# Linear attention followed by a shared expert and top-two routed experts

A Trainium2 kernel in raw Bass, and a series of changes to it. Each change is traced through the code, then its result is given.

The kernel walks eight batches of 512 tokens through layer norms, linear attention with a per-head state, and an expert feed-forward whose shared expert sits in weight slot 0. Every compute engine follows the same step list (`ORDER`, `LAST_ORDER`, `TAIL`), so attention for one batch interleaves with feed-forward chunks ("G", "H", "D") of the batch before. Weights and activations are split into fp16 high and low halves. PE multiplies them into PSUM, ScalarE makes SiLU and the high halves, Vector makes products and low halves, and Pool computes roots, gathers and scatters. All order comes from counting semaphores and from the in-order queue of each engine. After the tail, slots 1 to 8 serve the routed tiles, and a last pass normalises and adds the result.

## The inputs

The reference program's inputs, by name, type and shape:

~~~text
L0_attn_x: float32 [8, 512, 256]
L0_attn_Wqkv_w: float32 [768, 256]
L0_attn_Wqkv_b: float32 [768]
L0_attn_gn_w: float32 [256]
L0_attn_gn_b: float32 [256]
L0_attn_out_w: float32 [256, 256]
L0_attn_out_b: float32 [256]
L0_ffn_gate_w: float32 [8, 256]
L0_ffn_expert_gate: float32 [8, 704, 256]
L0_ffn_expert_up: float32 [8, 704, 256]
L0_ffn_expert_down: float32 [8, 256, 704]
L0_ffn_shared_gate: float32 [704, 256]
L0_ffn_shared_up: float32 [704, 256]
L0_ffn_shared_down: float32 [256, 704]
~~~

## The kernel

This version passes the check below. Parts that the changes do not touch are left out, as marked.

~~~python
from contextlib import ExitStack
import concourse.bass as bass
from concourse import mybir
F32 = mybir.dt.float32
F16 = mybir.dt.float16
I32 = mybir.dt.int32
BF16 = mybir.dt.bfloat16
ALU = mybir.AluOpType
ACT = mybir.ActivationFunctionType
AX = mybir.AxisListType
P = 128
B, S, D = 8, 512, 256
HD = 8
TOK = B * S
NT = S // P
KD = D // P
E = 8
F = 704
FC = 6
GU = 2 * F
GJ = GU // P
TW = 256
TT = TW // P
NTILE = 2 * TOK // TW + E - 1
NCOL = NTILE * TT
NTB = TOK // P
EPS = 1e-5
X_SCALE = 2.0 ** 11
SLOT_GU = 2 * KD * GU
SLOT_DN = FC * 2 * D
NSLOT = E + 1
ORDER = [("G", 0), ("ln1_stats",), ("H", 0), ("ctx",), ("G", 1), ("ctx_out",), ("channel_stats",), ("H", 1), ("G", 2), ("group_mean",), ("H", 2),
# ... lines 33 to 39 left out
FIRST_HALF = ("ln1_stats", "ln1_apply", "turn1", "turn1_out", "q", "q_out", "kv", "kv_out", "state", "state_out")
LAST_ORDER = [("G", 0), ("ctx",), ("H", 0), ("route_probs", 0), ("ctx_out",), ("G", 1), ("channel_stats",), ("H", 1), ("G", 2), ("group_mean",),
# ... lines 42 to 47 left out
TAIL = [("G", 0), ("G", 1), ("H", 0), ("H", 1), ("G", 2), ("D", 0), ("route_top1", 1), ("H", 2), ("route_top2", 1), ("D", 1), ("prep_max", 0),
# ... lines 49 to 55 left out
KV_USES = [10, 11, 12, 13]
NA = 3
USES_FIRST = [TURN1, TURN1 + 1, QU, QU + 1] + KV_USES + [STATE]
USES_SECOND = [CTX, CTX + 1, GMEAN, GVAR, OUT, OUT + 1, TURN2, TURN2 + 1, LOGIT]
TERMS = [(k, hw, hx) for k in range(KD) for hw, hx in ((0, 0), (0, 1), (1, 0))]
def uses(b):
    first = USES_FIRST if not isinstance(b, int) or b < B - 1 else []
    second = USES_SECOND if not isinstance(b, int) or b >= 0 else []
    return sorted(first + second)
def build(nc, x_in, gu_in, dn_in, wqkv_in, wout_in, cols_in, rows_in, out):
    xf = x_in.rearrange("b s d -> (b s) d")
    of = out.rearrange("b s d -> (b s) d")
    with ExitStack() as ctx:
        def sb(name, cols, dt=F32, parts=P):
            return ctx.enter_context(nc.sbuf_tensor(name, [parts, cols], dt))
        def sem(name):
            return ctx.enter_context(nc.semaphore(name))
        xn2_d = nc.dram_tensor("xn2_d", (TOK, D + E), F32, kind="Internal").ap()
        x2_d = nc.dram_tensor("x2_d", (TOK, D), F32, kind="Internal").ap()
        acc_d = nc.dram_tensor("acc_d", (TOK + P, D), F32, kind="Internal").ap()
# ... lines 76 to 131 left out
        def rt(n):
            return attw[:, 256 * n:256 * n + 256]
        r_p, r_t, r_o1, r_o2, r_m, r_c, r_s, r_x = (rt(n) for n in range(8))
        PART = ((0, NTB - NT), (NTB - NT, NTB))
        def part_of(a, n, per=E):
            return a[:, PART[n][0] * per:PART[n][1] * per]
        OHB = 4
# ... lines 139 to 146 left out
        GB = 4
        NGRP = B // GB
        y_rows = wdn[:, 0:B * 2048].bitcast(F32).rearrange("p (n t d) -> p n t d", n=B, t=NT)
        x2_rows = wgu[:, 0:B * 2048].bitcast(F32).rearrange("p (n t d) -> p n t d", n=B, t=NT)
        def rows_of(arr, g, r):
            return arr[:, bass.ds(GB * g + r, 1)].rearrange("p n t d -> p (n t) d")
        ps = [ctx.enter_context(nc.psum_tensor(f"ps{i}", [P, 512], F32)) for i in range(8)]
# ... lines 154 to 188 left out
        ctxn_made = sem("ctxn_made")
        nmr_made = sem("nmr_made")
        o_scaled = sem("o_scaled")
        xhl_made = sem("xhl_made")
        hi_x_made = sem("hi_x_made")
        logits_made = sem("logits_made")
        mx_made = sem("mx_made")
        diag_half = sem("diag_half")
        diag_made = sem("diag_made")
        max_spread = sem("max_spread")
        max_read = sem("max_read")
        scale_made = sem("scale_made")
        prep_hi = sem("prep_hi")
        prep_lo = sem("prep_lo")
        gu_done = sem("gu_done")
        silu_made = sem("silu_made")
        h_made = sem("h_made")
        hi_made = sem("hi_made")
        lo_made = sem("lo_made")
        dn_done = sem("dn_done")
        y_made = sem("y_made")
        y_stored = sem("y_stored")
        rt_link = sem("rt_link")
        diff_made = sem("diff_made")
        exp_made = sem("exp_made")
# ... lines 214 to 242 left out
        out_stored = sem("out_stored")
        def wait(eng, s, value):
            if not (isinstance(value, int) and value <= 0):
                eng.wait_ge(s, value)
        def slot_gu(slot, h, k, j, n=1):
            return wgu[:, bass.ds(slot * SLOT_GU + ((h * KD + k) * GJ + j) * P, n * P)]
        def slot_dn(slot, c, h):
            return wdn[:, bass.ds(slot * SLOT_DN + (h * FC + c) * D, D)]
        def piece_of(slot, h, n):
            if n < KD:
                at = slot * SLOT_GU + (h * KD + n) * GU
                return wgu[:, at:at + GU]
            at = slot * SLOT_DN + (h * FC + (n - KD) * FC // 2) * D
            return wdn[:, at:at + FC // 2 * D]
        def staged(gu, dn, n):
            return gu[:, n * GU:(n + 1) * GU] if n < KD else dn[:, (n - KD) * FC // 2 * D:(n - KD + 1) * FC // 2 * D]
        def scale_of(slot, n, lo=0, hi=P):
            return sc[lo:hi, bass.ds(slot * 4 + n, 1)]
        def passed(eng):
            eng.sem_inc(wait_passed, 1)
        READ = {LOGIT: (logits_made, 1, 1), STATE: (state_made, 1, 1), GMEAN: (gmean_made, 1, 1), GVAR: (gvar_made, 1, 1)}
# ... lines 264 to 266 left out
        def y_bank(u, tt):
            return (y_ps, att_ps)[u][tt][:, 0:D]
        def att_bank(n):
            return att_ps[n % NA]
        def bank_ready(pe, b, n):
# ... lines 272 to 276 left out
            s, per, count = READ[m]
            pe.wait_ge(s, (rnd + 1 if m in USES_FIRST else rnd) * per + count)
        def use_done(eng, b, n):
            before = 0 if isinstance(b, int) and b < 0 else len(USES_FIRST) + b * (len(USES_FIRST) + len(USES_SECOND))
            eng.wait_ge(att_done, before + uses(b).index(n) + 1)
        def steps(b):
            if isinstance(b, int) and b == B - 1:
                yield from LAST_ORDER
                return
            for step in ORDER:
                kind = step[0]
                if isinstance(b, int) and b < 0 and kind not in FIRST_HALF or isinstance(b, int) and b == 0 and kind in ("G", "D", "H"):
                    continue
                yield step
        def xg_ps(r):
            return ps[6 + r][:, :].rearrange("p (k s) -> p k s", k=KD)
        NG = 4
        block = ctx.enter_context(nc.Block())
        @block.sync
        def _(sp):
            def load_x(b):
                sp.dma_start(xn, xf[bass.ds(b * S, S), :].rearrange("(t p) d -> p t d", p=P)).then_inc(x_loaded, 16)
# ... lines 299 to 302 left out
            sp.dma_start(attw[:, 2048:2816], rows_in.rearrange("(o n) -> o n", o=1).to_broadcast([P, 3 * D])).then_inc(setup_loaded, 16)
            def load_stage(s, gu, dn):
                sp.dma_start(gu, gu_in[s]).then_inc(stage_loaded, 16)
                sp.dma_start(dn, dn_in[s]).then_inc(stage_loaded, 16)
            def stage_slot(s):
                sp.wait_ge(prep_lo, s * NG)
                load_stage(s, stg_gu, stg_dn)
            def batch(b):
                if not isinstance(b, int) or b > 0:
                    sp.wait_ge(xn2_stored, b * 16)
                    use_done(sp, b - 1, TURN2 + 1)
                sp.dma_start(xres, xf[bass.ds(b * S, S), :].rearrange("(t p) d -> p t d", p=P)).then_inc(xres_loaded, 16)
                sp.wait_ge(x2_made, b + 1)
                sp.dma_start(x2_d[bass.ds(b * S, S), :].rearrange("(t p) d -> p t d", p=P), xres).then_inc(x2_stored, 16)
                if not isinstance(b, int) or b > 0:
                    store_shared(2 * b - 2)
                sp.wait_ge(xn2_made, b + 1)
                sp.dma_start(xn2_d[bass.ds(b * S, S), 0:D].rearrange("(t p) d -> p t d", p=P), xres).then_inc(xn2_stored, 16)
                if not isinstance(b, int) or b < B - 1:
                    if not isinstance(b, int) or b < B - 2:
                        use_done(sp, b, STATE)
                        load_x(b + 2)
                    stage_slot(b + 1)
                if not isinstance(b, int) or b > 0:
                    store_shared(2 * b - 1)
            def store_shared(t):
                sp.wait_ge(y_made, (t + 3) * TT)
                sp.dma_start(acc_d[bass.ds(t * TW, TW), :].rearrange("(t p) d -> p t d", p=P),
                             ysb[:, :].rearrange("p (t d) -> p t d", t=TT)).then_inc(y_stored, 16)
# ... lines 332 to 341 left out
            sp.wait_ge(logits_made, B)
            sp.wait_ge(prep_lo, E * NG)
            load_stage(E, last_gu, last_dn)
            sp.wait_ge(comb_made, 2)
# ... lines 346 to 348 left out
            def load_rows(arr, src, loaded, flying):
                for n in range(B):
                    if n >= flying:
                        sp.wait_ge(loaded[(n - flying) % GB], 16 * ((n - flying) // GB + 1))
                    sp.dma_start(arr[:, n], src[n * S:(n + 1) * S, :].rearrange("(t p) d -> p t d", p=P)).then_inc(loaded[n % GB], 16)
# ... lines 354 to 363 left out
        def _(pool):
# ... lines 365 to 371 left out
            g.iota(iota_i, pattern=[[1, P]], base=0, channel_multiplier=0).then_inc(link_p, 1)
            pool.wait_ge(link_p, 7)
            g.affine_select(out=ident[:, :], in_=ident[:, :], compare_op=ALU.not_equal, fill=1.0, base=0,
                            pattern=[[-1, P]], channel_multiplier=1).then_inc(const_made, 1)
            g.affine_select(out=upper[:, :], in_=upper[:, :], compare_op=ALU.is_gt, fill=0.0, base=0,
                            pattern=[[1, P]], channel_multiplier=-1).then_inc(const_made, 1)
            m3 = mask[:, :].rearrange("p (h c) -> p h c", c=HD)
            g.affine_select(out=m3, in_=m3, compare_op=ALU.is_ge, fill=0.0, base=0,
                            pattern=[[-HD, P // HD], [0, HD]], channel_multiplier=1).then_inc(link_p, 1)
            pool.wait_ge(link_p, 8)
            g.affine_select(out=m3, in_=m3, compare_op=ALU.is_ge, fill=0.0, base=HD - 1,
                            pattern=[[HD, P // HD], [0, HD]], channel_multiplier=-1).then_inc(const_made, 1)
            g.tensor_copy(iota16[:, :], iota_i).then_inc(const_made, 1)
            g.iota(lohi_i[:, 0:NTB], pattern=[[P, NTB]], base=0, channel_multiplier=1).then_inc(link_p, 1)
            g.iota(posi[:, 0:E], pattern=[[-1, E]], base=E, channel_multiplier=0).then_inc(link_p, 1)
            pool.wait_ge(link_p, 10)
            g.tensor_copy(tokf[:, :], lohi_i[:, 0:NTB]).then_inc(const_made, 1)
            g.tensor_copy(rev[:, :], posi[:, 0:E]).then_inc(const_made, 1)
            def root(n, b, cols):
                pool.wait_ge(ve_made[n], b + 1)
                g.tensor_tensor(rstd[n][:, 0:cols], ve[n][:, 0:cols], mhalf[:, 0:cols], ALU.pow).then_inc(rstd_made[n], 1)
            def batch(b):
                for step in steps(b):
                    if step[0] == "ln1_stats":
                        root(LN1, b + 1, NT)
                    if step[0] == "ctx_norm":
                        root(GN, b, KD)
                    if step[0] == "lno_stats":
                        root(LNO, b, NT)
                    if step[0] == "x2":
                        root(LN2, b, NT)
            batch(-1)
            batch(0)
            for b in range(1, B):
                batch(b)
            for step in TAIL:
                if step[0] == "one_hots":
                    pool.wait_ge(remainders_made, 1)
                    for h in range(1, OHB):
                        j = OHB * step[1] + h
                        wait(pool, onehot_used, j - OHB + 1)
                        for m in range(2):
                            n = m * NTB + j
                            ins = g.tensor_scalar(oh_lo[:, h, m, :], iota16[:, :], lof[:, n:n + 1], None, ALU.is_equal)
                        ins.then_inc(onehot_lo_made, 1)
            pool.wait_ge(idx_made, 2)
            pool.wait_ge(xn2_stored, B * 16)
            pool.wait_ge(comb_stored, 16)
            def gather_x(i, r, first):
                if not first:
                    pool.wait_ge(xg_turned, i - 1)
                    pool.wait_ge(yw_made, i - 1)
                    pool.wait_ge(xg_loaded[r], 16 * (i - r))
                g.tensor_copy(idxc[:, 2 * r:2 * r + 2], idx[:, bass.ds(i * TT, TT)]).then_inc(idxc_made, 1)
                pool.wait_ge(idxc_made, i + 1)
                passed(pool)
                for t in range(TT):
                    g.indirect_dma_start(xg[:, r, t, :], None, xn2_d[:, :],
                                         bass.IndirectOffsetOnAxis(ap=idxc[:, 2 * r + t:2 * r + t + 1], axis=0)).then_inc(xg_loaded[r], 16)
            def scatter(i, r, ahead=True):
                pool.wait_ge(y_made, (2 * B + i + 3) * TT)
                g.tensor_copy(idxc[:, 4:6], idx_s[:, bass.ds(i * TT, TT)]).then_inc(idxs_made, 1)
                pool.wait_ge(idxs_made, i + 1)
                passed(pool)
                for t in range(TT):
                    g.indirect_dma_start(acc_d, bass.IndirectOffsetOnAxis(ap=idxc[:, 4 + t:5 + t], axis=0), ysb[:, t * D:(t + 1) * D], None,
                                         compute_op=ALU.add).then_inc(scattered, 16)
                    if t == 0 and ahead:
                        gather_x(i + 3, r, False)
                    pool.wait_ge(scattered, 16 * (TT * i + t + 1))
                    passed(pool)
                pool.sem_inc(y_added, 1)
            gather_x(0, 0, True)
            gather_x(1, 1, True)
            pool.wait_ge(y_stored, 16 * (2 * B + 1))
            pool.wait_ge(spare_rows, 16)
            gather_x(2, 0, False)
            with pool.Fori(0, (NTILE - 3) // 2) as pair:
# ... lines 450 to 453 left out
            with pool.Fori(0, NGRP) as k:
                for r in range(GB):
                    pool.wait_ge(x2_loaded[r], 16 * (k + 1))
                    pool.wait_ge(cmb_norm, NT * (GB * k + r + 1))
                    passed(pool)
                    g.tensor_tensor(rows_of(x2_rows, k, r), rows_of(x2_rows, k, r), rows_of(y_rows, k, r), ALU.add).then_inc(out_made, 1)
        @block.scalar
        def _(act):
# ... lines 462 to 467 left out
            for lo, hi in ((0, D), (D, 3 * D)):
                a.activation(wqkvT[:, 0, :, lo:hi], early[:, :, lo:hi], ACT.Copy, scale=colv[:, 6:7]).then_inc(w_hi_made, 1)
            act.wait_ge(setup_loaded, 48)
            def gate_up(t, c, slot):
                q = t * FC + c
                act.wait_ge(gu_done, q + 1)
                passed(act)
                if c < FC - 1:
                    a.activation(silu[:, c % 2 * TW:(c % 2 + 1) * TW], gu_ps[c % 2][:, 0:TW], ACT.Silu,
                                 scale=scale_of(slot, 0)).then_inc(silu_made, 1)
                else:
                    a.activation(silu[64:P, TW:2 * TW], gu_ps[1][0:64, 0:TW], ACT.Silu,
                                 scale=scale_of(slot, 0, 0, 64)).then_inc(silu_made, 1)
            def hidden_hi(t, c):
                q = t * FC + c
# ... lines 483 to 486 left out
                if c < FC - 1:
                    a.copy(o, h).then_inc(hi_made, 1)
                else:
                    a.copy(o[0:64], h[64:P])
                    a.copy(o[64:P], h[64:P]).then_inc(hi_made, 1)
            def y_out(t, u, slot, routed=None):
                act.wait_ge(dn_done, FC + (t + 1) * FC)
                if routed is None:
                    act.wait_ge(y_stored, 16 * (t + 1))
                else:
                    act.wait_ge(y_added, routed + 1)
                    act.wait_ge(yw_made, routed + 1)
                passed(act)
                for tt in range(TT):
                    by = scale_of(slot, 2) if routed is None else yw[:, TT * u + tt:TT * u + tt + 1]
                    ins = a.activation(ysb[:, tt * D:(tt + 1) * D], y_bank(u, tt), ACT.Copy, scale=by)
                    ins.then_inc(y_made, 1)
            def ffn_step(kind, n, t0, slot):
                t, c = t0 + n // FC, n % FC
                if kind == "H":
                    gate_up(t, c, slot)
                    if n > 0:
                        hidden_hi(t0 + (n - 1) // FC, (n - 1) % FC)
                    if n == 2 * FC - 1:
                        hidden_hi(t, c)
                elif kind == "D" and c == FC - 1:
                    y_out(t, 0, slot)
            def prep(s, n, gu, dn):
                act.wait_ge(scale_made, s + 1)
                wait(act, prep_lo, s * NG)
                a.activation(piece_of(s, 0, n), staged(gu, dn, n), ACT.Copy, scale=pw[:, 4 + n // KD:5 + n // KD]).then_inc(prep_hi, 1)
            def route_probs(n):
                act.wait_ge(diff_made, n + 1)
                a.activation(part_of(r_p, n), part_of(r_t, n), ACT.Exp).then_inc(exp_made, 1)
            def batch(b):
                for step in steps(b):
                    kind = step[0]
                    if kind in "GDH":
                        ffn_step(kind, step[1], 2 * b - 2, 0)
                    if kind == "route_probs":
                        route_probs(step[1])
                    if kind == "turn1_out":
                        for k in range(KD):
                            use_done(act, b, TURN1 + k)
                            a.activation(xq[:, 0, k, :], att_bank(TURN1 + k)[:, :], ACT.Copy, scale=X_SCALE).then_inc(xq_hi, 1)
                    if kind == "q_out":
                        for m in range(KD):
                            use_done(act, b, QU + m)
                            a.activation(qT[:, m, :], att_bank(QU + m)[:, :], ACT.Identity, bias=colv[:, m:m + 1],
                                         scale=colv[:, 7:8]).then_inc(q_made, 1)
                    if kind == "ctx_out":
                        for m in range(KD):
                            use_done(act, b, CTX + m)
                            a.copy(qT[:, m, :], att_bank(CTX + m)[:, :]).then_inc(ctx_made, 1)
                    if kind == "prep":
                        prep(b, step[1], stg_gu, stg_dn)
                    if kind == "lno_apply":
                        act.wait_ge(nmr_made, b + 1)
                        for t in range(NT):
                            a.activation(orow[:, t, :], orow[:, t, :], ACT.Identity, bias=nmr[:, t:t + 1], scale=rstd[LNO][:, t:t + 1]).then_inc(o_scaled, 1)
                    if kind == "turn2_out":
                        use_done(act, b, TURN2)
                        a.copy(xT[:, 0, :], att_bank(TURN2)[:, :]).then_inc(xT2a_made, 1)
                    if kind == "xhl":
                        act.wait_ge(xT2a_made, b + 1)
                        act.wait_ge(xT2b_made, b + 1)
                        for k in range(KD):
                            if k == 0:
                                wait(act, gu_done, 2 * FC * b)
                            a.activation(xhl_v[:, 0, k, :], xT[:, k, :], ACT.Copy, scale=X_SCALE).then_inc(hi_x_made, 1)
                    if kind == "logits_out":
                        use_done(act, b, LOGIT)
                        a.copy(logits[:, bass.ds(b * NT * E, NT * E)], att_bank(LOGIT)[:, 0:NT * E]).then_inc(logits_made, 1)
            batch(-1)
            batch(0)
# ... lines 562 to 569 left out
            def turned_x(i, r):
                act.wait_ge(xg_turned, i + 1)
                a.activation(xt16[:, r, 0], xg_ps(r), ACT.Copy, scale=X_SCALE).then_inc(xt_hi, 1)
            def routed(i, r, slot, before, turn=True):
                t = 2 * B + i
# ... lines 575 to 606 left out
            def deviation(g, r):
                act.wait_ge(cmb_ve, GB * g + r + 1)
                a.activation(cmb_dev[r], ve[r][:, :], ACT.Sqrt).then_inc(cmb_sd, 1)
            def scaling(g, r):
                act.wait_ge(cmb_nmr, GB * g + r + 1)
                passed(act)
                rows = rows_of(y_rows, g, r)
                for t in range(NT):
                    a.activation(rows[:, t, :], rows[:, t, :], ACT.Identity, bias=cmb_shift[r][:, t:t + 1],
                                 scale=rstd[r][:, t:t + 1]).then_inc(cmb_norm, 1)
            with act.Fori(0, NGRP) as g:
                for r in range(GB):
# ... lines 619 to 621 left out
        def _(pe):
# ... lines 623 to 625 left out
            def gate_up(t, c, slot, x, x_sem, x_count):
                q = t * FC + c
                if c == 0:
                    pe.wait_ge(x_sem, x_count)
                pe.wait_ge(h_made, q + 1)
                halves = ((c, 0), (5 + c, TW)) if c < FC - 1 else ((GJ - 1, 0),)
                for j, at in halves:
                    o = gu_ps[c % 2][:, at:at + TW]
                    for n, (k, hw, hx) in enumerate(TERMS):
                        ins = te.matmul(o, slot_gu(slot, hw, k, j), x(hx, k), start=(n == 0), stop=(n == len(TERMS) - 1))
                ins.then_inc(gu_done, 1)
            def down(t, u, c, slot, tiles_out=2):
                q = t * FC + c
                if c == 0:
                    pe.wait_ge(y_made, (t + tiles_out) * TT)
                pe.wait_ge(lo_made, q + 3)
                for tt in range(TT):
                    def h(hl):
                        at = (c * 2 + hl) * TW + tt * P
                        return hT[:, at:at + P]
                    pairs = ((0, 0), (0, 1), (1, 0)) if c < FC - 1 else ((0, 0), (0, 1))
                    for n, (hh, hw) in enumerate(pairs):
                        ins = te.matmul(y_bank(u, tt), h(hh), slot_dn(slot, c, hw), start=(c == 0 and n == 0),
                                        stop=(c == FC - 1 and n == 1))
                ins.then_inc(dn_done, 1)
            def ffn_step(kind, n, t0, b):
                t, c = t0 + n // FC, n % FC
                if kind == "G":
                    u = n // FC
                    gate_up(t, c, 0, lambda h, k: xhl_v[:, h, k, u * TW:(u + 1) * TW], xhl_made, b * KD)
                elif kind == "D":
                    down(t, 0, c, 0)
            def spread(s):
                pe.wait_ge(diag_made, s + 2)
                wait(pe, max_read, s + 1)
                te.matmul(max_ps[:, 0:2 * P], ones16[:, :], diag[:, :], start=True, stop=True).then_inc(max_spread, 1)
            def turn(b, n, rows, made, count):
                pe.wait_ge(made, count)
                for k in range(KD):
                    bank_ready(pe, b, n + k)
                    for t in range(NT):
                        ins = te.transpose(att_bank(n + k)[:, t * P:(t + 1) * P], rows[:, t, k * P:(k + 1) * P], ident[:, :])
                    ins.then_inc(att_done, 1)
# ... lines 669 to 741 left out
            for step in TAIL:
# ... lines 743 to 752 left out
                if kind == "invert":
                    for h in range(OHB):
                        j = OHB * step[1] + h
                        pe.wait_ge(onehot_made, j + 1)
                        wait(pe, onehot_lo_made, (OHB - 1) * step[1] + h)
                        for m in range(2):
                            ins = te.matmul(att_ps[1][:, 0:80], oh_lo[:, h, m, :], oh_hi[:, h, m, :], start=(j == 0 and m == 0), stop=(j == NTB - 1 and m == 1))
# ... lines 760 to 769 left out
            def routed(i, r, slot, before, turn=True, later=None):
                t = 2 * B + i
                def gu(c):
                    gate_up(t, c, slot, lambda h, k: xt16[:, r, h, k, :], xt_lo, i + 1)
                gu(0)
# ... lines 775 to 792 left out
            def expert_of(i):
                return pe.value_load(eid[0:1, bass.ds(i, 1)], min_val=1, max_val=E)
            pe.wait_ge(prep_lo, NSLOT * NG)
            turn_x(0, 0, True)
            slot0 = expert_of(0)
# ... lines 798 to 815 left out
        def _(dve):
# ... lines 817 to 819 left out
            def weight_scale():
# ... lines 821 to 828 left out
                dve.wait_ge(max_read, 1)
                v.tensor_scalar(pw[:, 0:1], mxa[:, 0:1], 2.0 ** -30, None, ALU.max).then_inc(setup_link, 1)
                dve.wait_ge(setup_link, 2)
                v.tensor_scalar(pw[:, 2:3].bitcast(I32), pw[:, 0:1].bitcast(I32), 0x7F800000, None, ALU.bitwise_and).then_inc(setup_link, 1)
                dve.wait_ge(setup_link, 3)
                v.reciprocal(pw[:, 0:1], pw[:, 2:3]).then_inc(setup_link, 1)
                dve.wait_ge(setup_link, 4)
                v.tensor_scalar(colv[:, 6:7], pw[:, 0:1], 2.0 ** 14, None, ALU.mult)
                v.tensor_scalar(colv[:, 7:8], pw[:, 2:3], 2.0 ** -14 / X_SCALE, None, ALU.mult).then_inc(wscale_made, 1)
                dve.wait_ge(wscale_made, 1)
            def weight_lo():
                for n, (lo, hi) in enumerate(((0, D), (D, 3 * D))):
                    dve.wait_ge(w_hi_made, n + 1)
                    v.scalar_tensor_tensor(out=wqkvT[:, 1, :, lo:hi], in0=early[:, :, lo:hi], scalar=colv[:, 6:7], in1=wqkvT[:, 0, :, lo:hi],
                                           op0=ALU.mult, op1=ALU.subtract).then_inc(w_lo_made, 1)
                dve.wait_ge(setup_loaded, 48)
                dve.wait_ge(const_made, 6)
            L_FIRST, L_SECOND, L_PREP = 2, 9, 4
            links = [0]
            def linked(ins, base):
                ins.then_inc(link_v, 1)
                links[0] += 1
                dve.wait_ge(link_v, base + links[0])
            def link_base(b):
                return 0 if isinstance(b, int) and b < 0 else L_FIRST + b * (L_FIRST + L_SECOND + L_PREP)
# ... lines 854 to 861 left out
            def normalise(rows, n):
                for t in range(NT):
                    ins = v.tensor_scalar(rows[:, t, :], rows[:, t, :], mv[n][:, 2 * t:2 * t + 1], rstd[n][:, t:t + 1], ALU.subtract, ALU.mult)
                return ins
            def gate_up(t, c, slot):
                q = t * FC + c
                dve.wait_ge(silu_made, q + 1)
                dve.wait_ge(lo_made, q + 1)
                lo = 0 if c < FC - 1 else 64
                up = gu_ps[c % 2][:, TW:2 * TW] if c < FC - 1 else gu_ps[1][64:P, 0:TW]
                v.scalar_tensor_tensor(out=hf[lo:P, c % 2 * TW:(c % 2 + 1) * TW], in0=up, scalar=scale_of(slot, 1, lo, P),
                                       in1=silu[lo:P, c % 2 * TW:(c % 2 + 1) * TW], op0=ALU.mult, op1=ALU.mult).then_inc(h_made, 1)
            def hidden_lo(t, c):
                q = t * FC + c
                dve.wait_ge(hi_made, q + 1)
                h = hf[:, c % 2 * TW:(c % 2 + 1) * TW]
                hi = hT[:, c * 2 * TW:c * 2 * TW + TW]
                if c < FC - 1:
                    lo = hT[:, c * 2 * TW + TW:(c + 1) * 2 * TW]
                    v.tensor_tensor(lo, h, hi, ALU.subtract).then_inc(lo_made, 1)
                else:
                    v.tensor_tensor(hi[64:P], h[64:P], hi[64:P], ALU.subtract).then_inc(lo_made, 1)
            def ffn_step(kind, n, t0, slot):
                if kind == "H":
                    gate_up(t0 + n // FC, n % FC, slot)
                    if n > 0:
                        hidden_lo(t0 + (n - 1) // FC, (n - 1) % FC)
                    if n == 2 * FC - 1:
                        hidden_lo(t0 + n // FC, n % FC)
            def prep_max(s, n, gu, dn):
                dve.wait_ge(stage_loaded, 32 * (s + 1))
                part = staged(gu, dn, n) if n < KD else dn
                v.tensor_reduce(mx[:, n:n + 1], part, AX.X, ALU.max, apply_absolute_value=True).then_inc(mx_made, 1)
            def prep_diag(s):
                dve.wait_ge(mx_made, 3 * s + 3)
                dve.wait_ge(max_spread, s + 1)
                v.tensor_scalar(diag[:, 0:P], ident[:, :], mx[:, 0:1], None, ALU.mult).then_inc(diag_half, 1)
                v.tensor_scalar(diag[:, P:2 * P], ident[:, :], mx[:, 2:3], None, ALU.mult)
                dve.wait_ge(diag_half, s + 1)
                v.scalar_tensor_tensor(out=diag[:, 0:P], in0=ident[:, :], scalar=mx[:, 1:2], in1=diag[:, 0:P], op0=ALU.mult, op1=ALU.max).then_inc(diag_made, 1)
            def prep_scale(s, base):
                dve.wait_ge(max_spread, s + 2)
                wait(dve, prep_lo, s * NG)
                def l2(ins):
                    linked(ins, base)
                v.tensor_reduce(mxa[:, 0:2], max_ps[:, 0:2 * P].rearrange("p (a n) -> p a n", a=2), AX.X, ALU.max).then_inc(max_read, 1)
                dve.wait_ge(max_read, s + 2)
                l2(v.tensor_scalar(pw[:, 0:2], mxa[:, 0:2], 2.0 ** -30, None, ALU.max))
                l2(v.tensor_scalar(pw[:, 2:4].bitcast(I32), pw[:, 0:2].bitcast(I32), 0x7F800000, None, ALU.bitwise_and))
                l2(v.reciprocal(pw[:, 0:2], pw[:, 2:4]))
                v.tensor_scalar(pw[:, 4:6], pw[:, 0:2], 2.0 ** 14, None, ALU.mult)
                v.tensor_scalar(scale_of(s, 0), pw[:, 2:3], 2.0 ** -14 / X_SCALE, None, ALU.mult)
                v.tensor_scalar(scale_of(s, 1), pw[:, 0:1], 2.0 ** -17 / X_SCALE, None, ALU.mult)
                l2(v.scalar_tensor_tensor(out=pw[:, 6:7], in0=pw[:, 2:3], scalar=pw[:, 2:3], in1=pw[:, 3:4], op0=ALU.mult, op1=ALU.mult))
                v.tensor_scalar(scale_of(s, 2), pw[:, 6:7], 2.0 ** -11, None, ALU.mult).then_inc(scale_made, 1)
            def prep(s, n, gu, dn):
                dve.wait_ge(prep_hi, s * NG + n + 1)
                v.scalar_tensor_tensor(out=piece_of(s, 1, n), in0=staged(gu, dn, n), scalar=pw[:, 4 + n // KD:5 + n // KD], in1=piece_of(s, 0, n),
                                       op0=ALU.mult, op1=ALU.subtract).then_inc(prep_lo, 1)
            rlinks = [0]
            def rl(ins):
                ins.then_inc(rt_link, 1)
                rlinks[0] += 1
                dve.wait_ge(rt_link, rlinks[0])
            def te8(a):
                return a.rearrange("p (t e) -> p t e", e=E)
            def by_tile(a):
                return a.rearrange("p (t o) -> p t o", o=1).to_broadcast([P, a.shape[-1], E])
            ends, tiles, tiles_i, base_, n255 = (small[:, 128 + 8 * n:136 + 8 * n] for n in range(5))
            one8 = small[:, 168:176]
            def route(kind, n):
                count = PART[n][1] - PART[n][0]
                lg, pr, df, o1, o2, mm, cc, xx = (part_of(arr, n) for arr in (logits[:, :], r_p, r_t, r_o1, r_o2, r_m, r_c, r_x))
                m1, m2, mr, ms = (part_of(small[:, NTB * m:NTB * (m + 1)], n, 1) for m in range(4))
                w1, w2 = (part_of(wts[:, NTB * m:NTB * (m + 1)], n, 1) for m in range(2))
                rev_b = rev[:, :].rearrange("p (o e) -> p o e", o=1).to_broadcast([P, count, E])
                def first_of(dst, top):
                    rl(v.tensor_reduce(top, te8(pr), AX.X, ALU.max))
                    rl(v.tensor_tensor(te8(xx), te8(pr), by_tile(top), ALU.is_equal))
                    rl(v.tensor_tensor(te8(xx), te8(xx), rev_b, ALU.mult))
                    rl(v.tensor_reduce(mr, te8(xx), AX.X, ALU.max))
                    rl(v.tensor_tensor(te8(dst), rev_b, by_tile(mr), ALU.is_equal))
                if kind == "route_probs":
                    dve.wait_ge(logits_made, B - 1 + n)
                    rl(v.tensor_reduce(ms, te8(lg), AX.X, ALU.max))
                    v.tensor_tensor(te8(df), te8(lg), by_tile(ms), ALU.subtract).then_inc(diff_made, 1)
                if kind == "route_top1":
                    dve.wait_ge(exp_made, n + 1)
                    rl(v.tensor_reduce(ms, te8(pr), AX.X, ALU.add))
                    rl(v.reciprocal(mr, ms))
                    rl(v.tensor_tensor(te8(pr), te8(pr), by_tile(mr), ALU.mult))
                    first_of(o1, m1)
                if kind == "route_top2":
                    rl(v.scalar_tensor_tensor(out=pr, in0=o1, scalar=-2.0, in1=pr, op0=ALU.mult, op1=ALU.add))
                    first_of(o2, m2)
                    v.tensor_tensor(mm, o1, o2, ALU.add).then_inc(m_made, 1)
                    rl(v.tensor_tensor(ms, m1, m2, ALU.add))
                    rl(v.tensor_scalar(ms, ms, 1e-20, None, ALU.add))
                    rl(v.reciprocal(mr, ms))
                    v.tensor_tensor(w1, m1, mr, ALU.mult)
                    rl(v.tensor_tensor(w2, m2, mr, ALU.mult))
                    v.tensor_tensor(te8(df), te8(o1), by_tile(w1), ALU.mult)
                    rl(v.tensor_tensor(te8(cc), te8(o2), by_tile(w2), ALU.mult))
                    v.tensor_tensor(df, df, cc, ALU.add).then_inc(comb_made, 1)
                    if n == 0:
                        v.tensor_scalar(tokf[:, 0:NTB // 2], tokf[:, 0:NTB // 2], -float(TOK // 2), None, ALU.add)
                        v.tensor_scalar(tokf[:, NTB // 2:], tokf[:, NTB // 2:], 1.0 - TOK // 2, None, ALU.add)
                        rl(v.memset(one8, 1.0))
            def batch(b):
# ... lines 971 to 973 left out
                for step in steps(b):
# ... lines 975 to 987 left out
                    if kind == "turn1_out":
                        for k in range(KD):
                            dve.wait_ge(xq_hi, KD * (b + 1) + k + 1)
                            v.scalar_tensor_tensor(out=xq[:, 1, k, :], in0=att_bank(TURN1 + k)[:, :], scalar=X_SCALE, in1=xq[:, 0, k, :],
                                                   op0=ALU.mult, op1=ALU.subtract).then_inc(xq_lo, 1)
                    if kind == "kv_out":
                        t = step[1]
# ... lines 995 to 998 left out
                        use_done(dve, b, STATE)
                        for m in range(KD):
                            ins = v.tensor_tensor(state[:, m * P:(m + 1) * P], att_bank(STATE)[:, m * P:(m + 1) * P], mask[:, :], ALU.mult)
                        ins.then_inc(state_made, 1)
                    if kind.startswith("route"):
                        route(kind, step[1])
                    if kind == "prep_max":
                        prep_max(b, step[1], stg_gu, stg_dn)
                    if kind == "prep_diag":
                        prep_diag(b)
                    if kind == "prep_scale":
                        prep_scale(b, base)
                    if kind == "prep":
                        prep(b, step[1], stg_gu, stg_dn)
                    if kind == "channel_stats":
                        dve.wait_ge(ctx_made, KD * (b + 1))
                        for m in range(KD):
                            ins = v.bn_stats(st6[GN][:, 6 * m:6 * m + 6], qT[:, m, :])
                        linked(ins, base)
                        for m in range(KD):
                            ins = v.bn_aggr(gst[:, 2 * m:2 * m + 2], st6[GN][:, 6 * m:6 * m + 6])
                        ins.then_inc(gstat_made, 1)
                    if kind == "group_mean":
                        use_done(dve, b, GMEAN)
                        v.tensor_scalar(gst[:, 4:8], att_bank(GMEAN)[:, 0:4], 1.0 / HD, None, ALU.mult).then_inc(gmean_made, 1)
                        dve.wait_ge(gmean_made, b + 1)
# ... lines 1025 to 1065 left out
                    if kind == "xhl":
                        dve.wait_ge(xT2b_made, b + 1)
                        for k in range(KD):
                            dve.wait_ge(hi_x_made, KD * b + k + 1)
                            v.scalar_tensor_tensor(out=xhl_v[:, 1, k, :], in0=xT[:, k, :], scalar=X_SCALE, in1=xhl_v[:, 0, k, :],
                                                   op0=ALU.mult, op1=ALU.subtract).then_inc(xhl_made, 1)
                return links[0]
            assert batch(-1) == L_FIRST
# ... lines 1074 to 1077 left out
            links[0] = 0
            tail_base = link_base(B - 1) + L_SECOND + L_PREP
            for step in TAIL:
                kind = step[0]
                if kind in "GDH":
                    ffn_step(kind, step[1], 2 * B - 2, 0)
                if kind == "prep_max":
                    prep_max(B, step[1], last_gu, last_dn)
                if kind == "prep_diag":
                    prep_diag(B)
                if kind == "prep_scale":
                    prep_scale(B, tail_base)
                if kind == "prep":
                    prep(B, step[1], last_gu, last_dn)
                if kind in ("route_top1", "route_top2"):
                    route(kind, step[1])
                if kind == "route_slots":
                    dve.wait_ge(counted, 1)
                    dve.wait_ge(comb_made, 2)
                    rl(v.tensor_copy(r_c, att_ps[0][:, 256:512]))
                    for e in range(E):
                        ins = v.tensor_tensor_scan(te8(r_s)[:, :, e], ones[:, 0:NTB], te8(r_c)[:, :, e], 0.0, ALU.mult, ALU.add)
                    rl(ins)
                    rl(v.tensor_tensor(r_x, r_s, r_c, ALU.subtract))
                    rl(v.tensor_tensor(r_x, r_x, att_ps[0][:, 0:256], ALU.add))
                    rl(v.tensor_scalar(n255.bitcast(I32), te8(r_s)[:, NTB - 1, :], float(TW - 1), None, ALU.add))
# ... lines 1104 to 1125 left out
                if kind == "one_hots":
                    for h in range(OHB):
                        j = OHB * step[1] + h
                        wait(dve, onehot_used, j - OHB + 1)
                        for m in range(2):
                            n = m * NTB + j
# ... lines 1132 to 1146 left out
            def turned_x(i, r):
                dve.wait_ge(xt_hi, i + 1)
                v.scalar_tensor_tensor(out=xt16[:, r, 1].rearrange("p k s -> p (k s)"), in0=ps[6 + r][:, :], scalar=X_SCALE,
                                       in1=xt16[:, r, 0].rearrange("p k s -> p (k s)"), op0=ALU.mult, op1=ALU.subtract).then_inc(xt_lo, 1)
            def routed(i, r, slot, before, turn=True):
                t = 2 * B + i
                def gu(c):
                    gate_up(t, c, slot)
                gu(0)
# ... lines 1156 to 1216 left out
    def f32(name):
        return _np.asarray(inputs[name])
    def gate_up(g, u):
        g, u = (w.T.reshape(KD, P, F) for w in (g, u))
        n5 = 5 * P
        w = _np.concatenate([g[:, :, :n5], u[:, :, :n5], g[:, :, n5:], u[:, :, n5:]], axis=2)
        return w.transpose(1, 0, 2).reshape(P, KD * GU)
    def down(d):
        w = d.T
        w = _np.concatenate([w, w[5 * P:]], axis=0)
        return w.reshape(FC, P, D).transpose(1, 0, 2).reshape(P, FC * D)
    def by_partition(w):
        return w.T.reshape(KD, P, -1).transpose(1, 0, 2).reshape(P, -1)
# ... lines 1230 to 1243 left out
def kernel(**inputs):
# ... lines 1245 to 1249 left out
    for name, a in _laid_out(inputs).items():
        a = _np.ascontiguousarray(a)
        arrays[f"in_{name}"] = a
        args.append(nc.dram_tensor(f"in_{name}", a.shape, mybir.dt.from_np(a.dtype), kind="ExternalInput").ap())
    args.append(nc.dram_tensor("out_x", (B, S, D), F32, kind="ExternalOutput").ap())
# ... lines 1255 to 1258 left out
~~~

## The check

Each version is built for the chip and then run in the instruction-level simulator with its race detector on. The run must end, and the outputs must be finite and agree with the reference within bounds. A version can fail by a data race (a PSUM bank conflict among them), a semaphore race, a deadlock, NaN or inf, wrong values, a read of memory that it has not written, or a refusal by the build. The simulator fills memory that was never written with NaN and refuses most reads of bytes that still belong to an earlier tile.

## Change 1, to the kernel above

~~~diff
--- before.py
+++ after.py
@@ -884,6 +884,8 @@
             def ffn_step(kind, n, t0, slot):
                 if kind == "H":
                     gate_up(t0 + n // FC, n % FC, slot)
+                    if t0 < 2 * B - 2:
+                        return
                     if n > 0:
                         hidden_lo(t0 + (n - 1) // FC, (n - 1) % FC)
                     if n == 2 * FC - 1:
~~~

In the Vector block, `ffn_step` now returns after `gate_up` on every "H" step with `t0 < 2 * B - 2`, so the `hidden_lo` calls after it run only for later tiles. Two things are to be checked: whether `lo_made` reaches the `q + 1` and `q + 3` that Vector's `gate_up` and the PE's `down` wait for, and whether the `hT` parts that `hidden_lo` writes are filled before `down` reads them.

`lo_made` is raised by `hidden_lo`, once per chunk, and Vector's `gate_up` waits for `q + 1` of it. In the kernel, `gate_up` of chunk 1 needs 2 and stands ahead of `hidden_lo` of chunk 0 on the same queue, while `down` needs `q + 3` for the (q+1)-th `hidden_lo`. So the count starts at two. With the early return it stays at 2: chunks 0 and 1 pass, and chunk 2 waits for 3. The `hidden_lo` calls that remain, from `t0` = 14 on, lie behind chunk 2 on Vector's own queue.

PE takes `gu_ps[c % 2]` again every second chunk, so `pe.wait_ge(h_made, q + 1)` also includes two counts given ahead. Vector's two products bring `h_made` to 4. PE's `gate_up` of chunk 4 asks for 5, which only Vector's chunk 2 can supply.

The low parts of `hT` stay unfilled, but `down` of chunk 0 sits behind `lo_made` at 3 and cannot read them. Vector waits for its own later work, and PE waits for Vector.

Verdict: it deadlocks.

Result: the version deadlocked.

~~~text
DeadlockException: Deadlock detected!
simulate(): machine quiescent with 55 timeline(s) still parked — deadlock:
  core 0 I-2447: parked on DeviceAcquire { device: Engine { engine: PE, component: WAIT_STAGE }, role: OTHER, parts: DeviceParts { mask: 65535, mode: 0 } }
  core 0 I-2447: parked on SemWait { wait: SyncWait { sync_type: semaphore, id: 156, ant_name: Some("h_made"), wait_mode: sem_ge_imm, wait_value: Some(5), wait_reg: None }, receive_overhead_ns: 29 }
  core 0 I-2448: parked on DeviceAcquire { device: Engine { engine: PE, component: WAIT_STAGE }, role: OTHER, parts: DeviceParts { mask: 65535, mode: 0 } }
  core 0 I-2449: parked on DeviceAcquire { device: Engine { engine: PE, component: WAIT_STAGE }, role: OTHER, parts: DeviceParts { mask: 65535, mode: 0 } }
[cut]
~~~

## Change 2, to the kernel above

~~~diff
--- before.py
+++ after.py
@@ -198,6 +198,7 @@
         max_spread = sem("max_spread")
         max_read = sem("max_read")
         scale_made = sem("scale_made")
+        prep_scaled = sem("prep_scaled")
         prep_hi = sem("prep_hi")
         prep_lo = sem("prep_lo")
         gu_done = sem("gu_done")
@@ -387,6 +388,16 @@
             pool.wait_ge(link_p, 10)
             g.tensor_copy(tokf[:, :], lohi_i[:, 0:NTB]).then_inc(const_made, 1)
             g.tensor_copy(rev[:, :], posi[:, 0:E]).then_inc(const_made, 1)
+            def prep_low(s, n, gu, dn):
+                pool.wait_ge(prep_hi, s * NG + n + 1)
+                g.tensor_tensor(piece_of(s, 1, n), staged(gu, dn, n), piece_of(s, 0, n), ALU.subtract).then_inc(prep_lo, 1)
+            def prep(s, n, gu, dn):
+                pool.wait_ge(scale_made, s + 1)
+                g.tensor_scalar(staged(gu, dn, n), staged(gu, dn, n), pw[:, 4 + n // KD:5 + n // KD], None, ALU.mult).then_inc(prep_scaled, 1)
+                if n > 0:
+                    prep_low(s, n - 1, gu, dn)
+                if n == NG - 1:
+                    prep_low(s, n, gu, dn)
             def root(n, b, cols):
                 pool.wait_ge(ve_made[n], b + 1)
                 g.tensor_tensor(rstd[n][:, 0:cols], ve[n][:, 0:cols], mhalf[:, 0:cols], ALU.pow).then_inc(rstd_made[n], 1)
@@ -394,6 +405,8 @@
                 for step in steps(b):
                     if step[0] == "ln1_stats":
                         root(LN1, b + 1, NT)
+                    if step[0] == "prep":
+                        prep(b, step[1], stg_gu, stg_dn)
                     if step[0] == "ctx_norm":
                         root(GN, b, KD)
                     if step[0] == "lno_stats":
@@ -405,6 +418,8 @@
             for b in range(1, B):
                 batch(b)
             for step in TAIL:
+                if step[0] == "prep":
+                    prep(B, step[1], last_gu, last_dn)
                 if step[0] == "one_hots":
                     pool.wait_ge(remainders_made, 1)
                     for h in range(1, OHB):
@@ -512,9 +527,8 @@
                 elif kind == "D" and c == FC - 1:
                     y_out(t, 0, slot)
             def prep(s, n, gu, dn):
-                act.wait_ge(scale_made, s + 1)
-                wait(act, prep_lo, s * NG)
-                a.activation(piece_of(s, 0, n), staged(gu, dn, n), ACT.Copy, scale=pw[:, 4 + n // KD:5 + n // KD]).then_inc(prep_hi, 1)
+                act.wait_ge(prep_scaled, s * NG + n + 1)
+                a.copy(piece_of(s, 0, n), staged(gu, dn, n)).then_inc(prep_hi, 1)
             def route_probs(n):
                 act.wait_ge(diff_made, n + 1)
                 a.activation(part_of(r_p, n), part_of(r_t, n), ACT.Exp).then_inc(exp_made, 1)
@@ -652,6 +666,8 @@
                 t, c = t0 + n // FC, n % FC
                 if kind == "G":
                     u = n // FC
+                    if n == 0 and b == 1:
+                        pe.wait_ge(prep_lo, NG)
                     gate_up(t, c, 0, lambda h, k: xhl_v[:, h, k, u * TW:(u + 1) * TW], xhl_made, b * KD)
                 elif kind == "D":
                     down(t, 0, c, 0)
@@ -1008,8 +1024,6 @@
                         prep_diag(b)
                     if kind == "prep_scale":
                         prep_scale(b, base)
-                    if kind == "prep":
-                        prep(b, step[1], stg_gu, stg_dn)
                     if kind == "channel_stats":
                         dve.wait_ge(ctx_made, KD * (b + 1))
                         for m in range(KD):
@@ -1087,8 +1101,6 @@
                     prep_diag(B)
                 if kind == "prep_scale":
                     prep_scale(B, tail_base)
-                if kind == "prep":
-                    prep(B, step[1], last_gu, last_dn)
                 if kind in ("route_top1", "route_top2"):
                     route(kind, step[1])
                 if kind == "route_slots":
~~~

Weight preparation moves from Vector to Pool, with in-place scaling counted by `prep_scaled`, and the PE waits for `prep_lo` at `NG` before its first "G" step of batch 1. Two things are to be checked: whether that wait precedes every PE read of slot 0 and can be met, and whether `prep_scaled`, `prep_hi` and `prep_lo` order all accesses to the staged pieces and `pw`.

`steps` skips "G", "D" and "H" for batch 0, so the first reader of slot 0 is `gate_up` in "G" 0 of batch 1, directly after the new wait. `prep_lo` at 4 means that `prep_low(0, 0)` to `prep_low(0, 3)` are complete, and each waited for `prep_hi`, so the high halves stand too. Slot 0's preparation belongs to batch 0, and so does PE's `spread(0)` that it needs; both precede PE's wait. Routed tiles use slots 1 to 8, behind `pe.wait_ge(prep_lo, NSLOT * NG)`, 36.

Vector's `prep_max` reads the staged data before `scale_made`, because `prep_diag` waits for `mx_made` at `3 * s + 3`. Pool scales after `scale_made`, ScalarE copies after `prep_scaled`, Pool subtracts after `prep_hi`, and SP reloads after `prep_lo` at `s * NG`. Vector rewrites `pw` behind `wait(dve, prep_lo, s * NG)`, when Pool's reads of it are over; `scale_made` follows that wait, so it also stands in for the `prep_lo` wait that ScalarE's `prep` loses.

All these Pool operands span 128 partitions, so each Q7 core meets only its own rows. The factor is a power of two (mask `0x7F800000`, reciprocal, `2.0 ** 14`), so scaling in place leaves the halves' values unchanged.

Verdict: it passes the check.

Result: the version passed the check.

## Change 3, to the kernel above

~~~diff
--- before.py
+++ after.py
@@ -652,6 +652,8 @@
                 t, c = t0 + n // FC, n % FC
                 if kind == "G":
                     u = n // FC
+                    if n == 0 and b == 1:
+                        pe.wait_ge(prep_lo, NG)
                     gate_up(t, c, 0, lambda h, k: xhl_v[:, h, k, u * TW:(u + 1) * TW], xhl_made, b * KD)
                 elif kind == "D":
                     down(t, 0, c, 0)
~~~

The PE's `ffn_step` gains a wait for `prep_lo` to reach `NG` before the `gate_up` of step "G" 0 in batch 1. Two things are to be checked: whether all `NG` increments of `prep_lo` for slot 0 can happen without any PE work queued behind this wait, and whether `b` is a plain integer there, so that `b == 1` selects that one batch.

`prep_lo` is raised by Vector's `prep(s, n)`, once per piece, so slot 0 gives 4, which is `NG`. Those steps belong to batch 0. Each waits for `prep_hi` from ScalarE, which waits for `scale_made` at 1. Vector's `prep_scale(0)` waits for `max_spread` at 2, and that comes from PE's `spread(0)`, also in batch 0. The waits on `prep_lo` at `s * NG` are for 0 here, and `wait` drops them. `steps` skips "G", "D" and "H" for batch 0, so no feed-forward chunk enters the chain. "G" 0 is the first step of `ORDER`, so the new wait stands behind PE's share of batch 0 and ahead of nothing that slot 0 needs.

PE's own loop is in lines left out, but `steps` gives `LAST_ORDER` only to an integer `b`, and Pool's loop over the same steps is `for b in range(1, B)`, so `b == 1` can be taken to compare plain numbers. The condition also needs `n == 0`, so one wait is added. `prep_lo` only rises, towards the 36 of `NSLOT * NG`, so a threshold of 4 stays met once reached. The wait writes no data and consumes no count.

Verdict: it passes the check.

Result: the version passed the check.
